# A change to a kernel

A Trainium2 kernel in raw Bass. Each change is traced through the code before it is run; then its result is given, and at the end why.

## The inputs

From the reference program:

~~~python
kernel_name = 'mk_decoder_preln_d1_seqx_r8_863f4c'
~~~

The reference program's inputs, by name, type and shape:

~~~text
x: float32 [64, 64, 128]
ctx_1024: float32 [64, 64, 128]
L0_attn_W_in: float32 [256, 128]
L0_attn_b_in: float32 [256]
L0_attn_W_s: float32 [128, 128]
L0_attn_b_s: float32 [128]
L0_attn_W_o: float32 [128, 128]
L0_attn_b_o: float32 [128]
L0_ffn_router_w: float32 [7, 128]
L0_ffn_routing_bias: float32 [7]
L0_ffn_sw1: float32 [352, 128]
L0_ffn_sw2: float32 [128, 352]
L0_ffn_sw3: float32 [352, 128]
L0_ffn_ew1: float32 [7, 352, 128]
L0_ffn_ew2: float32 [7, 128, 352]
L0_ffn_ew3: float32 [7, 352, 128]
~~~

## The kernel

This version passes the check below. Parts that the changes do not touch are left out, as marked.

~~~python
from contextlib import ExitStack
import numpy as np
import concourse.bass as bass
from concourse import mybir
F32 = mybir.dt.float32
F32R = mybir.dt.float32r
BF16 = mybir.dt.bfloat16
I32 = mybir.dt.int32
U32 = mybir.dt.uint32
ALU = mybir.AluOpType
ACT = mybir.ActivationFunctionType
AX_X = mybir.AxisListType.X
P = 128
NSEQ, T, D = 64, 64, 128
TOK = NSEQ * T
NT = TOK // P
CT = 4
NC = NT // CT
CW = CT * P
NE = 7
SH = NE
HID = 352
KC = 3
KW = [128, 128, HID - 256]
NS = (TOK - NE) // P + NE
NB4 = (NS + 2) // 4
ROW = D + 2
GT = 8
NG = NT // GT
CAP = TOK + P
TABLE = NE * CAP + (NS - NT) * P
EPS = 1e-5
BIG = 1e30
class Track:
    def __init__(self, sem):
        self.sem, self.n = sem, 0
    def __call__(self, ins, by=1):
        self.n += by
        ins.then_inc(self.sem, by)
        return (self.sem, self.n)
def after(eng, *marks):
    for m in marks:
        if m is not None:
            eng.wait_ge(m[0], m[1])
def program(nc, x, ctx, ctxT, w_gT, w_v, b_in, w_sT, b_s, w_oT, b_o, router, r_bias, w13, w2, out):
    pe, dve, act, pool, sp = nc.tensor, nc.vector, nc.scalar, nc.gpsimd, nc.sync
    stack = ExitStack()
    with stack:
        def sem(name):
            return stack.enter_context(nc.semaphore(name))
        def sb(name, shape, dt=F32, at=stack, side=None):
            return at.enter_context(nc.sbuf_tensor(name, shape, dt, side=side))
        pe_done, dve_done, act_done, pool_done = (Track(sem(n)) for n in ("pe_done", "dve_done", "act_done", "pool_done"))
        bank = [stack.enter_context(nc.psum_tensor(f"bank{i}", [P, 512], F32)) for i in range(8)]
        def load(eng, dst, src, name):
            s = sem(name)
            eng.dma_start(dst, src).then_inc(s, 16)
            return (s, 16)
        def rows(ap):
            return ap.rearrange("b t d -> (b t) d").rearrange("(n p) d -> p n d", p=P)
        dist = nc.dram_tensor("dist", [NSEQ, T, T], F32, kind="Internal").ap()
        routed = nc.dram_tensor("routed", [TABLE, ROW], F32, kind="Internal").ap()
        xr = sb("xr", [P, NT, D])
# ... lines 64 to 69 left out
        ident = sb("ident", [P, P])
# ... lines 71 to 76 left out
        BNR = 4
# ... lines 78 to 82 left out
        cn = sb("cn", [P, NT, D])
        middle = sb("middle", [P, NT])
        reach = sb("reach", [P, NT])
        def fetch_table(func):
            act_done(act.activation(scratch[:, :], ident[0:1, 0:1], func))
            after(act, (act_done.sem, act_done.n))
# ... lines 89 to 118 left out
        Q = NSEQ
        HT2 = T // 2
        RR = 4
        near = sb("near", [P, HT2, T], at=early, side="right")
        dd = sb("dd", [P, HT2, T], at=early, side="right")
        R = sb("R", [P, RR, T + 1])
        even = sb("even", [P, T], BF16)
        odd = sb("odd", [P, T], BF16)
        W = sb("W", [P, HT2 + 1])
        swap = sb("swap", [P, P])
        both = sb("both", [P, Q], BF16)
        crossing = sb("crossing", [P, T])
        mirror = sb("mirror", [P, 7])
        apart = sb("apart", [P, Q], BF16)
# ... lines 133 to 142 left out
        def moments(k, c, src_ready):
            g = len(bn_read) % BNR
            after(dve, src_ready, bn_read[-BNR] if len(bn_read) >= BNR else None)
            marks = [dve_done(dve.bn_stats(bn[:, g, t, :], xr[:, c * CT + t, :])) for t in range(CT)]
            for t in range(CT):
                after(dve, marks[t])
                m = dve_done(dve.bn_aggr(mvs[:, k, c * CT + t, :], bn[:, g, t, :]))
            bn_read.append(m)
            return m
        def rstd_of(k, c, m):
            s = slice(c * CT, (c + 1) * CT)
            after(dve, m)
            m = dve_done(dve.tensor_scalar(ve[:, k, s], mvs[:, k, s, 1], EPS, None, ALU.add))
            after(pool, m, m_half)
            return pool_done(pool.tensor_tensor(rstds[:, k, s], ve[:, k, s], half[:, s], ALU.pow))
        def ln_stats(k, c, src_ready):
            return rstd_of(k, c, moments(k, c, src_ready))
        def normalise(k, n, dst):
            return dve_done(dve.tensor_scalar(dst, xr[:, n, :], mvs[:, k, n, 0:1], rstds[:, k, n:n + 1], ALU.subtract, ALU.mult))
        with ExitStack() as st:
# ... lines 163 to 217 left out
            X_T, Z, SV, OUT, S_T, NORM, AB = bank[0:7]
            after(act, m_ident)
            fetch_table(ACT.Sigmoid)
            def keep_warm(count):
                for _ in range(count):
                    pe_done(pe.matmul(bank[7][:, :], warm[:, 0:P], warm[:, :], start=True, stop=True))
# ... lines 224 to 232 left out
            def fold_biases():
                after(act, m_w[3], m_w[4])
                act_done(act.mul(bias[:, 3:4], bias[:, 0:1], -1.0))
                m_nb = act_done(act.mul(bias[:, 4:5], bias[:, 2:3], -1.0))
                after(act, m_bin, m_nb)
                return act_done(act.activation(bias[:, 5:6], NORM[:, 0:1], ACT.Identity, bias=bias[:, 4:5], scale=-1.0))
# ... lines 239 to 242 left out
            SC = NSEQ // NC
            def fetch_distances(c, count=SC):
                sp.wait_ge(s_dist[c % 2], (c // 2 + 1) * 16)
                for u in range(2):
                    sp.dma_start(near[u * Q + c * SC:u * Q + c * SC + count, :, :],
                                 dist[c * SC:c * SC + count, u * HT2:(u + 1) * HT2, :]).then_inc(s_near, 16)
            def old(name, c):
                return hist.get((name, c))
            def mark(name, c, m):
                hist[(name, c)] = m
                return m
            def need(name, c):
                assert c < 0 or (name, c) in hist, (name, c)
                return hist.get((name, c))
            def span(c):
                return slice(c * CT, (c + 1) * CT)
            def stats_in(c):
                mark("mom0", c, moments(0, c, x_in[c]))
            def variance_in(c):
                mark("rstd", c, rstd_of(0, c, need("mom0", c)))
# ... lines 263 to 276 left out
            def gates_of(c):
                gate_of(c)
                value_of(c)
            def gate_of(c):
                b = c % 2
                after(pe, need("xnT", c), m_w[0], need("keep", c - 1))
                mark("Zp", c, pe_done(pe.matmul(Z[:, :], w_g[:, :], xnT[:, b, :], start=True, stop=True)))
            def value_of(c):
                b = c % 2
                after(pe, need("xnT", c), m_fold, need("tanh", c - 1))
                mark("SVp", c, pe_done(pe.matmul(SV[:, :], w_sv[:, :], xnT[:, b, :], start=True, stop=True)))
            def squash(c):
                squash_gate(c)
                squash_value(c)
            def squash_gate(c):
                b = c % 2
                after(act, need("Zp", c), need("scan", c - 2), m_bias)
                mark("keep", c, act_done(act.activation(keep[:, b, :], Z[:, :], ACT.Sigmoid, bias=bias[:, 3:4], scale=-1.0)))
            def squash_value(c):
                b = c % 2
                after(act, need("SVp", c))
                mark("tanh", c, act_done(act.activation(sv[:, b, :], SV[:, :], ACT.Tanh, bias=bias[:, 5:6], scale=-1.0)))
            def squares(c):
                b = c % 2
                after(act, cn_in[c], need("sq", c - 2))
                for t in range(CT):
                    m = act_done(act.activation(sq[:, b, t, :], cn[:, c * CT + t, :], ACT.Square, accum_out=norms[:, c, 1, t:t + 1]))
                mark("sq", c, m)
            def values(c):
                b = c % 2
                after(dve, need("keep", c), need("tanh", c))
                mark("gv", c, dve_done(dve.scalar_tensor_tensor(gv[:, b, :], keep[:, b, :], 1.0, sv[:, b, :], ALU.subtract, ALU.mult)))
            def scan_states(c):
                b = c % 2
                after(dve, need("gv", c))
                m = dve_done(dve.memset(keep[:, b, 0:CW:T], 0.0))
                after(dve, m, need("OUTp", c - 2))
                mark("scan", c, dve_done(dve.tensor_tensor_scan(h[:, b, :], keep[:, b, :], gv[:, b, :], 0.0, ALU.mult, ALU.add)))
            def project(c):
                b = c % 2
                o = OUT if c < NC - 1 else SV
                after(pe, m_bo2, need("x1", c - 1) if c < NC - 1 else need("tanh", c))
                pe_done(pe.matmul(o[:, :], one_r[:, :], bo_2[:, None, :].to_broadcast([P, CT, D]), start=True, stop=False, skip_group_check=True))
                after(pe, need("scan", c), m_w[5])
                for t in range(CT):
                    m = pe_done(pe.matmul(o[:, t * D:(t + 1) * D], h[:, b, t * P:(t + 1) * P], w_o[:, :], start=False, stop=True, skip_group_check=True))
                mark("OUTp", c, m)
            def joined(c):
                s = span(c)
                o = OUT if c < NC - 1 else SV
                after(dve, need("OUTp", c), need("xadd", c))
                mark("x1", c, dve_done(dve.tensor_tensor(xr[:, s, :], o[:, :].rearrange("p (t d) -> p t d", d=D), xr[:, s, :], ALU.add)))
            def state_stats(c):
                mark("mom1", c, moments(1, c, need("x1", c)))
# ... lines 331 to 346 left out
            def state_normed(c):
                b = c % 2
                own = 1 if c < NC - 2 else CT
                after(dve, need("rstd1", c), need("sTt", c - 2))
                for t in range(own):
                    mark("sn_dve", c, mark(("sn", t), c, normalise(1, c * CT + t, sn[:, b, t, :])))
                if own < CT:
                    after(act, need("shift1", c), need("sTt", c - 2))
                    for t in range(own, CT):
                        n = c * CT + t
                        mark("sn", c, act_done(act.activation(sn[:, b, t, :], xr[:, n, :], ACT.Identity, bias=shift1[:, b, t:t + 1], scale=rstds[:, 1, n:n + 1])))
            def state_turned(c):
                b = c % 2
                after(pe, need("sn_dve", c), need("sn", c) if c < NC - 2 else None, need("sT", c - 1))
                for t in range(CT):
                    m = pe_done(pe.transpose(S_T[:, t * P:(t + 1) * P], sn[:, b, t, :], ident[:, :]))
                m_t = mark("sTt", c, m)
                after(pe, need("halves", c), need("normT", c - 1), m_bias)
                m_nt = mark("normt", c, pe_done(pe.transpose(NORM[:, 0:P], halves[:, b, :].bitcast(F32), ident[:, :])))
                after(act, m_t, need("ABp", c - 2))
                mark("sT", c, act_done(act.mul(sT[:, b, :], S_T[:, :], -2.0)))
                after(act, m_nt)
                mark("normT", c, act_done(act.copy(normT[:, b, :], NORM[:, 0:P])))
            def last_turned():
                c, b = NC - 1, (NC - 1) % 2
                after(pe, need("sT", c - 1), need("x1", c - 1))
                for part in range(2):
                    o = (S_T, OUT)[part]
                    for t in range(2 * part, 2 * part + 2):
                        pe.wait_ge(*need(("sn", t), c))
                        m = pe_done(pe.transpose(o[:, t % 2 * P:(t % 2 + 1) * P], sn[:, b, t, :], ident[:, :]))
                    if part == 0:
                        after(pe, need("halves", c), need("normT", c - 1))
                        m_nt = mark("normt", c, pe_done(pe.transpose(NORM[:, 0:P], halves[:, b, :].bitcast(F32), ident[:, :])))
                    after(act, m, need("ABp", c - 2))
                    mark("sT", c, mark(("sT", part), c, act_done(act.mul(sT[:, b, 2 * part * P:2 * (part + 1) * P], o[:, 0:2 * P], -2.0))))
                    if part == 0:
                        after(act, m_nt)
                        mark("normT", c, act_done(act.copy(normT[:, b, :], NORM[:, 0:P])))
            def last_product():
                c, b = NC - 1, (NC - 1) % 2
                after(pe, m_pick, cT_in[c], need("xnT", c), need("keep", c))
                for part in range(2):
                    o = (X_T, Z)[part]
                    pe.wait_ge(*need(("sT", part), c))
                    for t in range(2 * part, 2 * part + 2):
                        a = slice(t * P, (t + 1) * P)
                        pe_done(pe.matmul(o[:, a], cT[:, c * CW + t * P:c * CW + (t + 1) * P], sT[:, b, a], start=True, stop=False, skip_group_check=True))
                        pe.wait_ge(*need("normT", c))
                        pe_done(pe.matmul(o[:, a], pick_r[:, 0, t, :], normT[:, b, :], start=False, stop=False, skip_group_check=True))
                        mark(("ABt", t), c, pe_done(pe.matmul(o[:, a], normT[:, b, :], pick_r[:, 1, t, :], start=False, stop=True, skip_group_check=True)))
            def product(c):
                b = c % 2
                after(pe, need("sT", c), need("normT", c), m_pick, cT_in[c], need("d2", c - 1))
                for t in range(CT):
                    a = slice(t * P, (t + 1) * P)
                    pe_done(pe.matmul(AB[:, a], cT[:, c * CW + t * P:c * CW + (t + 1) * P], sT[:, b, a], start=True, stop=False, skip_group_check=True))
                    pe_done(pe.matmul(AB[:, a], pick_r[:, 0, t, :], normT[:, b, :], start=False, stop=False, skip_group_check=True))
                    mark("ABp", c, pe_done(pe.matmul(AB[:, a], normT[:, b, :], pick_r[:, 1, t, :], start=False, stop=True, skip_group_check=True)))
            def evict(c):
                b = c % 2
                after(act, need("ABp", c))
                if c >= 2:
                    act.wait_ge(s_dist[b], c // 2 * 16)
                for q in range(2):
                    r = slice(q * T, (q + 1) * T)
                    m = mark("d2", c, act_done(act.activation(d2[r, b, :, :], AB[r, :].rearrange("p (t j) -> p t j", t=CT)[:, :, r], ACT.Relu)))
                if c:
                    fetch_distances(c - 1)
                after(sp, m)
                sp.dma_start(dist_rows[:, c * CT:(c + 1) * CT, :], d2[:, b, :, :]).then_inc(s_dist[b], 16)
            def evict_last_two():
# ... lines 419 to 421 left out
                for q in range(2):
                    r = slice(q * T, (q + 1) * T)
                    m = mark("d2", c, dve_done(dve.tensor_scalar(d2[r, b, :, :], AB[r, :].rearrange("p (t j) -> p t j", t=CT)[:, :, r], 0.0, None, ALU.max)))
                fetch_distances(c - 1)
# ... lines 426 to 429 left out
                for part in range(2):
                    o, two = (X_T, Z)[part], slice(2 * part, 2 * part + 2)
                    after(dve, need(("ABt", 2 * part + 1), c))
                    for q in range(2):
                        r = slice(q * T, (q + 1) * T)
                        left = o[r, :].rearrange("p (t j) -> p t j", t=CT)[:, two, r]
                        m = dve_done(dve.tensor_scalar(d2[r, b, two, :], left, 0.0, None, ALU.max))
# ... lines 437 to 457 left out
            after(act, m_one, m_bo)
            act_done(act.copy(one_r[:, :], one[:, :]))
            m_bohi = act_done(act.copy(bo_hi[:, :], bo[:, :]))
            squares(0)
            gates_of(1)
# ... lines 463 to 468 left out
            after(dve, m)
            m = dve_done(dve.tensor_scalar(bo_lo[:, :], bo_lo[:, :], ident[:, 1:2], None, ALU.mult))
            after(dve, m)
            m_bo2 = dve_done(dve.scalar_tensor_tensor(bo_2[:, :], bo_hi[:, :].bitcast(F32), ident[:, 0:1], bo_lo[:, :], ALU.mult, ALU.add))
            squares(1)
            for c in range(NC - 2):
# ... lines 475 to 488 left out
                if c == 0:
                    after(act, m_pick)
                    m_pick = act_done(act.copy(pick_r[:, :, :, :], pick[:, :, :, None].to_broadcast([P, 2, CT, P])))
                else:
                    state_turned(c - 1)
# ... lines 494 to 532 left out
        m1 = pool_done(pool.iota(prio_i[:, :], [[-1, NE]], base=NE, channel_multiplier=0))
        m2 = pool_done(pool.iota(i128_i[:, :], [[P, NT]], base=0, channel_multiplier=0))
        after(pool, m1)
        pool_done(pool.tensor_copy(prio[:, :], prio_i[:, :]))
# ... lines 537 to 558 left out
        m_tri = pool_done(pool.memset(fill[:, ROW - 1:ROW].bitcast(I32), 1 << 20))
        pool_done(pool.tensor_copy(swap[:, 0:Q], ident[:, Q:P]))
        pool_done(pool.tensor_copy(swap[:, Q:P], ident[:, 0:Q]))
        pool_done(pool.tensor_tensor(both[:, :], ident[:, 0:Q], ident[:, Q:P], ALU.add))
        m = pool_done(pool.tensor_scalar(crossing[:, :], iota_f[:, 0:T], 2.0, 1.0, ALU.mult, ALU.add))
        after(pool, m)
        m = pool_done(pool.tensor_scalar(crossing[Q:P, :], iota_f[Q:P, 0:T], -2.0, 2.0 * T - 1.0, ALU.mult, ALU.add))
        for k, (start, far) in enumerate(((1.0, -1.0), (0.0, 2.0 * T))):
            after(pool, m)
            m = pool_done(pool.memset(mirror[:, k:k + 1], start))
            after(pool, m)
            m = pool_done(pool.memset(mirror[Q:P, k:k + 1], far))
        after(pool, m)
        m = pool_done(pool.memset(mirror[:, 2:3], 0.5))
        after(pool, m)
        m = pool_done(pool.memset(mirror[:, 3:4], -0.5))
        for a in (1, 3):
            after(pool, m)
            m = pool_done(pool.memset(mirror[a * HT2:(a + 1) * HT2, 2:3], -0.5))
        for a in (1, 2, 3):
            after(pool, m)
            m = pool_done(pool.memset(mirror[a * HT2:(a + 1) * HT2, 3:4], (2 * T if a == 3 else T) - 0.5))
        after(pool, m)
        pool_done(pool.tensor_scalar(mirror[:, 4:5], mirror[:, 2:3], -0.5, None, ALU.mult))
        pool_done(pool.tensor_scalar(mirror[:, 5:6], mirror[:, 3:4], -1.0, None, ALU.mult))
        pool_done(pool.tensor_scalar(mirror[:, 6:7], mirror[:, 2:3], 0.5, None, ALU.mult))
        pool_done(pool.tensor_scalar(apart[:, :], both[:, :], -1.0, None, ALU.mult))
        pool_done(pool.tensor_copy(one_b[:, :], ident[:, :]))
        pool_done(pool.tensor_scalar(less_b[:, :], ident[:, :], -1.0, None, ALU.mult))
        pool_done(pool.memset(even_pad[:, 0:1], 0.0))
        m_mirror = pool_done(pool.tensor_copy(even_pad[:, 1:], even[:, :]))
        after(pool, m_mirror)
        loan = sb("loan", [P, NT, D])
        w13_hi = sb("w13_hi", [P, NE, 2 * HID], F32R)
        w13_lo = sb("w13_lo", [P, NE, 2 * HID], F32R)
        sh_hi = sb("sh_hi", [P, 2 * HID], F32R)
        sh_lo = sb("sh_lo", [P, 2 * HID], F32R)
        with ExitStack() as st:
            ROWS = [slice(0, 7), slice(7, 14), slice(14, 21), slice(21, 28), slice(28, 32)]
# ... lines 598 to 601 left out
            F = sb("F", [P, HT2, T + 1], BF16, at=st)
# ... lines 603 to 609 left out
            Wd = sb("Wd", [P, 2, 2, T], BF16, at=st)
            act_done(act.mul(minus_r[:, :], ident[:, :], -1.0))
            fetch_table(ACT.Sqrt)
            blocks = [slice(0, 2), slice(2, 6), slice(6, 14), slice(14, 32)]
            for e in (pe, dve, act, pool):
                after(e, *stage1_end)
# ... lines 616 to 622 left out
            for r in blocks:
                a = slice(r.start * T, r.stop * T)
                act_done(act.activation(ahead[0][:, a], ahead[1][:, a], ACT.Sqrt))
                m_dd.append(act_done(act.activation(back[0][:, a], back[1][:, ::-1][:, a], ACT.Sqrt)))
            after(sp, m_tri, m_dd[-1])
            m_rb = load(sp, rb[:, :], r_bias.rearrange("(a e) -> a e", a=1).broadcast_to([P, NE]), "l_rb")
            spare = routed[NE * CAP:, :].rearrange("(k p) r -> p k r", p=P)
            m_spare = load(sp, spare, fill[:, None, :].to_broadcast([P, NS - NT, ROW]), "spare_out")
            row_dd = [next((m_dd[k] for k, r in enumerate(blocks) if r.start == i), None) for i in range(HT2)]
            def keep_busy(count):
                for _ in range(count):
                    pe_done(pe.matmul(bank[5][:, :], warm[:, 0:P], warm[:, :], start=True, stop=True))
# ... lines 635 to 637 left out
            LOW, STOP, STEP = bank[2:5], bank[0:2], bank[6:8]
            weights = {}
            def pieces(flats, wide, loads):
                cuts = [slice(a, min(a + CW, loads[1] * wide)) for a in range(0, loads[1] * wide, CW)]
                return [tuple(f[:, a] for f in flats) + (loads[0][a.start // wide], loads[0][(a.stop - 1) // wide]) for a in cuts]
            PIECES = pieces((raw_flat, hi_flat, lo_flat), 2 * HID, (m_w13, NE))
            PIECES += pieces((w13_sh, sh_hi, sh_lo), 2 * HID, ({0: m_w13[SH]}, 1))
            def rest_bank(k):
                return LOW[k % len(LOW)][:, 0:PIECES[k][0].shape[1]]
            def high_part(k):
                raw, hi, lo, m1, m2 = PIECES[k]
                after(act, m1, m2)
                weights["hi", k] = act_done(act.copy(hi, raw))
                o = rest_bank(k)
                after(pe, m1, m2, weights.get(("lo", k - len(LOW))))
                pe_done(pe.matmul(o, ident[:, :], raw, start=True, stop=False))
                pe.wait_ge(*weights["hi", k])
                weights["rest", k] = pe_done(pe.matmul(o, minus_r[:, :], hi, start=False, stop=True))
            def low_part(k):
                act.wait_ge(*weights["rest", k])
                weights["lo", k] = act_done(act.copy(PIECES[k][2], rest_bank(k)))
            def gates(k):
                r = ROWS[k]
                after(act, m_nl[r.stop - 1], m_pads)
                m_gate[k] = act_done(act.mul(gate2[:, r, 1:], nl[:, r, :], 2.0 * T))
            def stops(k):
                r = ROWS[k]
                n = r.stop - r.start
                o = STOP[k % 2][:, 0:n * (T + 1)]
                after(pe, m_pads, m_mirror, m_F.get(k - 2))
                pe_done(pe.matmul(o, one_b[:, :], even_pad[:, None, :].to_broadcast([P, n, T + 1]), start=True, stop=False))
                after(pe, m_up[r.stop - 1])
                m_stop[k] = pe_done(pe.matmul(o, one_b[:, :], yu[:, r, :].rearrange("q i j -> q (i j)"), start=False, stop=True))
            def spread(k):
                r = ROWS[k]
                n = r.stop - r.start
                after(dve, m_stop[k], m_gate[k])
                flat = [a[:, r, :].rearrange("q i j -> q (i j)") for a in (F, gate2)]
                m_F[k] = dve_done(dve.tensor_tensor_scan(*flat, STOP[k % 2][:, 0:n * (T + 1)], 0.0, ALU.max, ALU.min))
            def step_by_tensor(k):
                r = ROWS[k]
                n = r.stop - r.start
                o = STEP[k % 2][:, 0:n * T]
                after(pe, m_F[k], m_dF.get(k - 2))
                pe_done(pe.matmul(o, one_b[:, :], F[:, r, 1:], start=True, stop=False))
                m = pe_done(pe.matmul(o, less_b[:, :], F[:, r, 0:T], start=False, stop=True))
                after(act, m)
                m_dF[k] = act_done(act.copy(dF[:, r, :].rearrange("q i j -> q (i j)"), o))
            def step_by_vector(k):
                r = ROWS[k]
                after(dve, m_F[k])
                m_dF[k] = dve_done(dve.tensor_tensor(dF[:, r, :], F[:, r, 1:], F[:, r, 0:T], ALU.subtract))
            gates_at = {r.stop: k for k, r in enumerate(ROWS)}
            stops_at = {r.stop: k for k, r in enumerate(ROWS) if r.stop < HT2}
            spread_at = {r.stop + 3: k for k, r in enumerate(ROWS) if r.stop < HT2}
            after(dve, m_pads, m_early)
            m_row = None
            SW, WT = bank[1], bank[0]
            split_at = {8: 0, 10: 1, 12: 2, 15: 3, 17: 4, 19: 5, 22: 6}
            first = len(split_at)
            step_at = {r.stop + 5: k for k, r in enumerate(ROWS) if r.stop + 5 <= HT2}
            for i in range(HT2 + 1):
                before, here = R[:, i % RR, :], R[:, (i + 1) % RR, :]
# ... lines 701 to 728 left out
                if i in step_at:
                    step_by_tensor(step_at[i])
            last = R[:, HT2 % RR, :]
            after(pe, m_row, m_mirror, m_F[len(ROWS) - 2])
            m_sw = pe_done(pe.matmul(SW[:, 0:T + 1], swap[:, :], last, start=True, stop=True))
            stops(len(ROWS) - 1)
            step_by_tensor(len(ROWS) - 2)
            after(dve, m_sw)
            m_turned = dve_done(dve.tensor_copy(meet[:, :], SW[:, T:0:-1]))
            after(dve, m_turned)
            m_meet = dve_done(dve.tensor_tensor(meet[:, :], meet[:, :], SW[:, T - 1::-1], ALU.min))
            after(dve, m_meet)
            m_total = dve_done(dve.tensor_tensor(total[:, :], last[:, 1:], meet[:, :], ALU.add))
            spread(len(ROWS) - 1)
            step_by_vector(len(ROWS) - 1)
            after(dve, m_total)
            m_least = dve_done(dve.tensor_reduce(least[:, :], total[:, :], AX_X, ALU.min))
            after(dve, m_least, m_mirror)
            m_slot = dve_done(dve.scalar_tensor_tensor(slot[:, :], total[:, :], least[:, :], crossing[:, :], ALU.is_le, ALU.mult))
            after(dve, m_slot)
            m_best = dve_done(dve.tensor_reduce(best[:, :], slot[:, :], AX_X, ALU.max))
            after(dve, m_best)
            m = dve_done(dve.tensor_scalar(W[:, HT2:HT2 + 1], best[:, :], mirror[:, 0:1], mirror[:, 1:2], ALU.mult, ALU.add))
            row_block = {r.stop - 1: k for k, r in enumerate(ROWS)}
            for i in range(HT2 - 1, 0, -1):
                after(dve, m, m_dF[row_block[i]] if i in row_block else None)
                m = dve_done(dve.scalar_tensor_tensor(junk[:, :], odd[:, :], W[:, i + 1:i + 2], dF[:, i, :], ALU.is_le, ALU.mult,
                                                      accum_out=W[:, i:i + 1]))
                if i % 2 == 0:
                    k = first + (HT2 - 2 - i) // 2
                    if k < len(PIECES):
                        high_part(k)
                    if first < k <= len(PIECES):
                        low_part(k - 1)
                if i == 16:
                    after(pe, m)
                    keep_busy(16)
            after(dve, m, m_wd)
            for k in range(2):
                dve_done(dve.tensor_copy(Wd[0:Q, k, :, 0:HT2], W[0:Q, None, k:k + HT2].to_broadcast([Q, 2, HT2])))
            for k in range(2):
                turned = W[Q:P, ::-1][:, k:k + HT2]
                m = dve_done(dve.tensor_copy(Wd[Q:P, k, :, HT2:T], turned[:, None, :].to_broadcast([Q, 2, HT2])))
            after(pe, m)
            lines = [Wd[:, k, :, :].rearrange("q a i -> q (a i)") for k in range(2)]
            pe_done(pe.matmul(WT[:, 0:Q], lines[0], both[:, :], start=True, stop=False))
            m_sum = pe_done(pe.matmul(WT[:, 0:Q], lines[1], both[:, :], start=False, stop=True))
            pe_done(pe.matmul(SW[:, 0:Q], lines[0], apart[:, :], start=True, stop=False))
            m_paths = pe_done(pe.matmul(SW[:, 0:Q], lines[1], both[:, :], start=False, stop=True))
            keep_busy(8)
            sums, gaps = (a[:, 0:Q].rearrange("p (n h) -> p n h", h=2) for a in (WT, SW))
            after(dve, m_sum)
            for h2 in range(2):
                r = slice(h2 * T, (h2 + 1) * T)
                m_mid = dve_done(dve.tensor_scalar(middle[r, :], sums[r, :, h2], mirror[r, 4:5], mirror[r, 5:6], ALU.mult, ALU.add))
            stage2_end = [m_paths] + [(t.sem, t.n) for t in (dve_done, act_done, pool_done)]
            after(dve, m_paths)
            for h2 in range(2):
                r = slice(h2 * T, (h2 + 1) * T)
                m_reach = dve_done(dve.tensor_scalar(reach[r, :], gaps[r, :, h2], mirror[r, 6:7], 0.125, ALU.mult, ALU.add))
        class Region:
            def __init__(self, a):
                self.flat, self.at = a[:, :, :].rearrange("p n d -> p (n d)"), 0
            def take(self, *shape, parts=P):
                n = int(np.prod(shape))
                a = self.flat[0:parts, self.at:self.at + n]
                self.at += n
                assert self.at <= NT * D
                names = " ".join("abc"[:len(shape)])
                return a.rearrange(f"p ({names}) -> p {names}", **dict(zip(names.split(), shape))) if len(shape) > 1 else a
        room = Region(loan)
        g = room.take(2, CW)
        y = room.take(4, D)
        lg, th, oh, key, t1 = (room.take(GT, NE) for _ in range(5))
        pm, km, first, sc, inv = (room.take(GT) for _ in range(5))
        total_e, cnt, te, ends = (room.take(NE) for _ in range(4))
        lt = room.take(NE, NT)
        ekc, skc = (room.take(NS, NE, parts=1) for _ in range(2))
        ekf, ekr, started_at = (room.take(NS, parts=1) for _ in range(3))
        mk = sb("mk", [P, 2, CT, P])
        early.close()
        xT = sb("xT", [P, TOK])
        pay = sb("pay", [P, NT, ROW])
        shift = sb("shift", [P, NT])
        xT_hi = sb("xT_hi", [P, 2, CW], F32R)
        xT_lo = sb("xT_lo", [P, 2, CW], F32R)
        XB = 12
        xs = sb("xs", [P, XB, ROW])
        h = sb("h_ffn", [P, 2, KC, CW])
        xs_hi = sb("xs_hi", [P, 2, P], F32R)
        xs_lo = sb("xs_lo", [P, 2, P], F32R)
        s_put, s_x3 = sem("s_put"), sem("x3_out")
        fetch_table(ACT.Silu)
        for e in (pe, dve, act, pool, sp):
            after(e, *stage2_end)
        m_id = pool_done(pool.iota(pay[:, :, ROW - 1:].bitcast(I32), [[P, NT], [1, 1]], base=0, channel_multiplier=1))
        ALIGN, X_T, RING, Y, ROUTE = bank[0], bank[2], (bank[3], bank[4], bank[5], bank[1]), bank[6], bank[7]
        NR = len(RING)
        RANK = ROUTE[:, 256:256 + NE * GT].rearrange("p (e n) -> p e n", n=GT)
        TOTAL = ROUTE[:, 384:384 + NE]
        OWN = 2
        def distance_to_middle(c):
            after(act, m_mid, m_iota, old("al", c - 2))
            for t in range(CT):
                mark(("abs", t), c, act_done(act.activation(mk[:, c % 2, t, :], iota_f[:, :], ACT.Abs,
                                                            bias=middle[:, c * CT + t:c * CT + t + 1])))
        def mask(c):
            dve.wait_ge(*m_reach)
            for t in range(CT):
                n = c * CT + t
                dve.wait_ge(*old(("abs", t), c))
                mark(("mask", t), c, dve_done(dve.tensor_scalar(mk[:, c % 2, t, :], mk[:, c % 2, t, :], reach[:, n:n + 1], None, ALU.is_le)))
        def align(c):
            after(pe, old("x2", c - 1))
            for t in range(CT):
                pe.wait_ge(*old(("mask", t), c))
                m = pe_done(pe.matmul(ALIGN[:, t * D:(t + 1) * D], mk[:, c % 2, t, :], cn[:, c * CT + t, :], start=True, stop=True))
            mark("al", c, m)
        def add_aligned(c):
            s = slice(c * CT, (c + 1) * CT)
            dve.wait_ge(*old("al", c))
            m = mark("x2", c, dve_done(dve.tensor_tensor(xr[:, s, :], ALIGN[:, :].rearrange("p (t d) -> p t d", d=D), xr[:, s, :], ALU.add)))
            m = mark("rstd", c, ln_stats(2, c, m))
            if c < OWN:
                return
            after(pool, m)
            m = pool_done(pool.tensor_tensor(shift[:, s], mvs[:, 2, s, 0], rstds[:, 2, s], ALU.mult))
            after(pool, m, m_minus)
            mark("shift", c, pool_done(pool.tensor_tensor(shift[:, s], shift[:, s], minus[:, s], ALU.mult)))
        def normed(c):
            if c < OWN:
                dve.wait_ge(*old("rstd", c))
                for t in range(CT):
                    m = normalise(2, c * CT + t, pay[:, c * CT + t, 0:D])
                mark("norm", c, m)
                return
            act.wait_ge(*old("shift", c))
            for t in range(CT):
                n = c * CT + t
                m = act_done(act.activation(pay[:, n, 0:D], xr[:, n, :], ACT.Identity, bias=shift[:, n:n + 1], scale=rstds[:, 2, n:n + 1]))
            mark("norm", c, m)
        def turned(c):
            after(pe, old("norm", c), old("xT", c - 1))
            for t in range(CT):
                m = pe_done(pe.transpose(X_T[:, t * P:(t + 1) * P], pay[:, c * CT + t, 0:D], ident[:, :]))
            mark("turned", c, m)
        def keep_turned(c):
            act.wait_ge(*old("turned", c))
            mark("xT", c, act_done(act.copy(xT[:, c * CW:(c + 1) * CW], X_T[:, :])))
        def three(o, left, right):
            (a_hi, a_lo), (b_hi, b_lo) = left, right
            pe.matmul(o, a_hi, b_hi, start=True, stop=False, skip_group_check=True)
            pe.matmul(o, a_hi, b_lo, start=False, stop=False, skip_group_check=True)
            return pe.matmul(o, a_lo, b_hi, start=False, stop=True, skip_group_check=True)
        def split_x(c):
            b, a = c % 2, slice(c * CW, (c + 1) * CW)
            after(act, old("xT", c), old("up", c - 2))
            m = mark("xT_hi", c, act_done(act.copy(xT_hi[:, b, :], xT[:, a])))
            after(dve, m)
            mark("xT_lo", c, dve_done(dve.tensor_tensor(xT_lo[:, b, :], xT[:, a], xT_hi[:, b, :].bitcast(F32), ALU.subtract)))
        def logits(c):
            after(pe, old("xT", c), m_rt, old("clip", c // 2 - 1) if c % 2 == 0 else old("pos", c // 2 - 1))
            for t in range(CT):
                k = (c % 2) * CT + t
                n = c * CT + t
                m = pe_done(pe.matmul(ROUTE[:, k * (NE + 1):(k + 1) * (NE + 1)], xT[:, n * P:(n + 1) * P], rt[:, :], start=True, stop=True))
            mark("logit", c, m)
        def chain(ins):
            m = dve_done(ins)
            after(dve, m)
            return m
        def over_e(a):
            return a[:, :, None].to_broadcast([P, GT, NE])
        def route(r):
            n = slice(r * GT, (r + 1) * GT)
            by_tile = picked[:, :, 1:].rearrange("p e n -> p n e")
            after(dve, old("logit", 2 * r + 1), m_rb, old("tanh", r - 1))
            lgp = ROUTE[:, 0:GT * (NE + 1)].rearrange("p (n e) -> p n e", e=NE + 1)[:, :, 0:NE]
            mark("clip", r, chain(dve.tensor_tensor(lg[:, :, :], lgp, rb[:, None, :].to_broadcast([P, GT, NE]), ALU.add)))
# ... lines 908 to 934 left out
            dve.wait_ge(*m_inv)
            mark("w", r, dve_done(dve.tensor_tensor(pay[:, n, D], pm[:, :], inv[:, :], ALU.mult)))
            mark("w_sh", r, dve_done(dve.tensor_scalar(w_sh[:, n], inv[:, :], 0.5, None, ALU.mult)))
            flat = [a[:, :, :].rearrange("p e n -> p (e n)") for a in (before_t, restart, picked)]
# ... lines 939 to 943 left out
            after(pe, m_scan, old("pos", r - 1))
            pe_done(pe.matmul(RANK, tri[:, :], picked[:, :, 1:], start=True, stop=False))
            m_rank = mark("rank", r, pe_done(pe.matmul(RANK, ones[:, :], before_t[:, :, 0:GT], start=False, stop=True)))
            yield
            dve.wait_ge(*m_rank)
# ... lines 949 to 952 left out
        def put_rows(count):
            for n in range(putting["next"], min(putting["next"] + count, NT)):
                if not old("pos", n // GT):
                    break
                after(pool, old("pos", n // GT), old("w", n // GT), old("norm", n // CT), m_id if n == 0 else None)
                pool.indirect_dma_start(routed, bass.IndirectOffsetOnAxis(ap=pos_i[:, n:n + 1], axis=0), pay[:, n, :], None,
                                        bounds_check=TABLE - 1).then_inc(s_put, 16)
                putting["next"] = n + 1
        free = {("ring", 3): m_reach}
        def down(o, pieces):
            for k, (hk, w) in enumerate(pieces):
                ins = pe.matmul(o, hk, w, start=(k == 0), stop=(k == KC - 1), skip_group_check=True)
            return ins
        def up(c, k):
            j, kw = c * KC + k, KW[k]
            b = c % 2
            xc = xT_hi[:, b, :], xT_lo[:, b, :]
            raw = xT[:, c * CW:(c + 1) * CW]
            a, u = (2 * j) % NR, (2 * j + 1) % NR
            wa = slice(k * P, k * P + kw)
            wu = slice(HID + k * P, HID + k * P + kw)
            if c == 0:
                after(pe, m_w13[SH], old("xT", c), free.get(("ring", a)))
                m_a = pe_done(pe.matmul(RING[a][0:kw, :], w13_sh[:, wa], raw, start=True, stop=True))
                after(pe, free.get(("ring", u)))
# ... lines 978 to 984 left out
            m_g = free[("ring", a)] = act_done(act.activation(g[0:kw, j % 2, :], RING[a][0:kw, :], ACT.Silu))
            return m_u, m_g
        def multiply(c, k, m_u, m_g):
            j, kw = c * KC + k, KW[k]
            u = (2 * j + 1) % NR
            after(dve, m_g, m_u, free.get(("h", c % 2)) if k == 0 else None)
            m = dve_done(dve.tensor_tensor(h[0:kw, c % 2, k, :], RING[u][0:kw, :], g[0:kw, j % 2, :], ALU.mult))
            free[("ring", u)] = free[("g", j % 2)] = m
            return m
        def down_all(c, m_h):
            after(pe, m_h, m_w2[SH], old("x3", c - 1))
            for t in range(CT):
                r = slice(t * P, (t + 1) * P)
                m = pe_done(down(Y[:, t * D:(t + 1) * D], [(h[0:KW[k], c % 2, k, r], w2_sb[0:KW[k], SH, k, :]) for k in range(KC)]))
            free[("h", c % 2)] = m
            return m
        def finish_x3(c, m_y):
            assert old("w_sh", c // 2)
            after(dve, m_y, old("w_sh", c // 2))
            for t in range(CT):
                n = c * CT + t
                m = dve_done(dve.scalar_tensor_tensor(xr[:, n, :], Y[:, t * D:(t + 1) * D], w_sh[:, n:n + 1], xr[:, n, :], ALU.mult, ALU.add))
            mark("x3", c, m)
        def store_x3(c):
            after(sp, old("x3", c))
            sp.dma_start(rows(out)[:, c * CT:(c + 1) * CT, :], xr[:, c * CT:(c + 1) * CT, :]).then_inc(s_x3, 16)
        def shared():
            for c in range(NC):
# ... lines 1013 to 1027 left out
                yield
                m_mid = multiply(c, 1, *last)
                yield
                last = up(c, 2)
# ... lines 1032 to 1035 left out
                yield
            finish_shared(m_mid, multiply(NC - 1, KC - 1, *last))
        s_x, s_xh, s_xT, s_a, s_u, s_g, s_h, s_t, s_hT, s_y, s_ys = (sem("tile_" + n) for n in
            ("x", "x_hi", "x_lo", "a", "u", "silu", "h", "turned", "hT", "y", "y_out"))
        s_xi = [sem(f"tile_in{k}") for k in range(XB)]
        s_o = [sem(f"tile_put{k}") for k in range(4)]
        X = [bank[7][:, CW - P:], bank[1][:, CW - P:]]
        def turn_x(s):
            pe.wait_ge(s_xi[s % XB], (s // XB + 1) * 16)
            pe.transpose(X[s % 2], xs[:, s % XB, 0:D], ident[:, :]).then_inc(s_x, 1)
        def high_x(s):
            act.wait_ge(s_x, s + 1)
            act.copy(xs_hi[:, s % 2, :], X[s % 2]).then_inc(s_xh, 1)
        def low_x(s):
            dve.wait_ge(s_xh, s + 1)
            dve.tensor_tensor(xs_lo[:, s % 2, :], X[s % 2], xs_hi[:, s % 2, :].bitcast(F32), ALU.subtract).then_inc(s_xT, 1)
        def finish_shared(m_mid, m_h):
            c, o = NC - 1, (Y, X_T, ALIGN, RING[1])
            after(pe, m_mid, m_w2[SH], old("x3", c - 1), old("xT", c), old("x2", c), free[("ring", 1)])
            for t in range(CT):
                r = slice(t * P, (t + 1) * P)
                for k in range(KC - 1):
                    pe.matmul(o[t][:, 0:D], h[0:KW[k], c % 2, k, r], w2_sb[0:KW[k], SH, k, :], start=(k == 0), stop=False, skip_group_check=True)
            after(pe, old("assigned", 0)[1])
            turn_x(0)
# ... lines 1061 to 1064 left out
            for t in order:
                r = slice(t * P, (t + 1) * P)
                m = mark(("y", t), c, pe_done(pe.matmul(o[t][:, 0:D], h[0:KW[k], c % 2, k, r], w2_sb[0:KW[k], SH, k, :], start=False, stop=True, skip_group_check=True)))
            free[("h", c % 2)] = m
            turn_x(1)
            high_x(1)
            dve.wait_ge(*old("w_sh", c // 2))
            for t in order:
                n = c * CT + t
                dve.wait_ge(*old(("y", t), c))
                m = mark(("x3", t), c, dve_done(dve.scalar_tensor_tensor(xr[:, n, :], o[t][:, 0:D], w_sh[:, n:n + 1], xr[:, n, :], ALU.mult, ALU.add)))
            mark("x3", c, m)
            low_x(1)
        def assign_tiles():
            after(pe, old("pos", NG - 1))
            m = pe_done(pe.matmul(TOTAL, ones[:, :], before_t[:, :, GT], start=True, stop=True))
            yield
            after(dve, m)
            m_end = chain(dve.tensor_copy(fill_at[:, 0:NE], TOTAL[0:1, :]))
            chain(dve.tensor_tensor(cnt[:, :], TOTAL, first_row[:, :], ALU.subtract))
            chain(dve.tensor_tensor(lt[:, :, :], i128[:, None, 0:NT].to_broadcast([P, NE, NT]), cnt[:, :, None].to_broadcast([P, NE, NT]), ALU.is_lt))
            chain(dve.tensor_reduce(te[:, :], lt[:, :, :], AX_X, ALU.add))
            chain(dve.tensor_tensor_scan(ends[:, :], onesf[:, 0:NE], te[:, :], 0.0, ALU.mult, ALU.add))
            chain(dve.tensor_tensor(ekc[:, :, :], ends[0:1, None, 0:NE].to_broadcast([1, NS, NE]),
                                    iota_f[0:1, 0:NS, None].to_broadcast([1, NS, NE]), ALU.is_le))
            yield
            chain(dve.tensor_reduce(ekr[:, :], ekc[:, :, :], AX_X, ALU.add))
            chain(dve.tensor_tensor(skc[:, :, :], ekc[:, :, :], te[0:1, None, 0:NE].to_broadcast([1, NS, NE]), ALU.mult))
            chain(dve.tensor_reduce(started_at[:, :], skc[:, :, :], AX_X, ALU.add))
            chain(dve.tensor_tensor(started_at[:, :], iota_f[0:1, 0:NS], started_at[:, :], ALU.subtract))
            chain(dve.scalar_tensor_tensor(started_at[:, :], ekr[:, :], float(CAP // P), started_at[:, :], ALU.mult, ALU.add))
            m_rows = chain(dve.tensor_scalar(rows_at[:, 0:NS], started_at[:, :], float(P), None, ALU.mult))
            yield
            chain(dve.tensor_reduce(ekf[:, :], ekc[:, :, 0:NE - 1], AX_X, ALU.add))
            chain(dve.tensor_scalar(up_at[:, 0:NS], ekf[:, :], float(2 * HID), None, ALU.mult))
            m_ek = chain(dve.tensor_scalar(down_at[:, 2:NS + 2], ekf[:, :], float(KC * D), None, ALU.mult))
            mark("assigned", 0, (m_end, m_rows, m_ek))
        def advance(gens):
            return [gen for gen in gens if next(gen, "end") != "end"]
        expert, routing, parts = shared(), {}, iter((1, 2, 1) * NC)
        def due():
            next(expert)
        def third():
            for _ in range(next(parts)):
                next(expert)
        def step(r):
            if 0 <= r < NG:
                next(routing[r], None)
        distance_to_middle(0)
        distance_to_middle(1)
        mask(0)
        align(0)
        add_aligned(0)
        mask(1)
        keep_busy(8)
        distance_to_middle(2)
        align(1)
        normed(0)
        add_aligned(1)
        mask(2)
        keep_busy(4)
        turned(0)
        keep_turned(0)
        distance_to_middle(3)
        normed(1)
        due()
        third()
        due()
        third()
        align(2)
        add_aligned(2)
        mask(3)
        turned(1)
        keep_turned(1)
        distance_to_middle(4)
        logits(0)
        due()
        third()
        align(3)
        logits(1)
        for turn in range(3, NC + 1):
            r, fresh = (turn - 3) // 2, turn % 2 == 1
            if turn < NC:
                add_aligned(turn)
            due()
            if turn + 1 < NC:
                mask(turn + 1)
            if fresh:
                routing[r] = route(r)
            step(r)
            put_rows(4)
            normed(turn - 1)
            if fresh:
                step(r)
            third()
            if turn + 2 < NC:
                distance_to_middle(turn + 2)
            if fresh:
                step(r)
            turned(turn - 1)
            keep_turned(turn - 1)
            if turn + 1 < NC:
                align(turn + 1)
            if fresh:
                step(r)
            due()
            third()
            logits(turn - 1)
# ... lines 1173 to 1186 left out
        step(last)
        put_rows(NT)
        assign = assign_tiles()
        due()
# ... lines 1191 to 1199 left out
        A, U, Y, HT = (bank[3], bank[0]), (bank[4], bank[5]), (bank[7], bank[1]), (bank[6], bank[2])
# ... lines 1201 to 1203 left out
        def sp_tiles():
# ... lines 1205 to 1213 left out
            for c in range(4, NC - 2):
                store_x3(c)
            sp.wait_ge(s_put, NT * 16)
            after(sp, m_rows, m_spare, *((s_end[e], 16) for e in range(NE)))
            for s in range(NS):
# ... lines 1219 to 1226 left out
        def pe_tiles():
# ... lines 1228 to 1230 left out
            for s in range(NS + 2):
# ... lines 1232 to 1261 left out
                if 1 <= s <= NS:
# ... lines 1263 to 1265 left out
                    for q in range(KC):
                        m = pe.transpose(HT[j][0:KW[q], q * P:(q + 1) * P], g[:, j, q * P:q * P + KW[q]], ident[:, :])
                    m.then_inc(s_t, 1)
        def act_tiles():
            for s in range(NS + 1):
# ... lines 1271 to 1281 left out
                if s >= 1:
                    act.wait_ge(s_t, s)
                    if s >= 3:
                        act.wait_ge(s_y, s - 2)
                    act.copy(h[:, j, 0:2, 0:P], HT[j][:, 0:2 * P].rearrange("p (k t) -> p k t", k=2))
                    act.copy(h[0:KW[2], j, 2, 0:P], HT[j][0:KW[2], 2 * P:3 * P]).then_inc(s_hT, 1)
        def dve_tiles():
            for s in range(NS + 2):
# ... lines 1290 to 1303 left out
        def pool_tiles():
            pool.wait_ge(s_x3, NC * 16)
            for s in range(NS):
                pool.wait_ge(s_ys, s + 1)
                pool.indirect_dma_start(out_rows, bass.IndirectOffsetOnAxis(ap=xs[:, s % XB, ROW - 1:ROW].bitcast(U32), axis=0),
                                        y[:, s % 4, :], None, bounds_check=TOK - 1, oob_is_err=False,
                                          compute_op=ALU.add).then_inc(s_o[s % 4], 16)
        after(pe, m_ek, *m_w2.values(), *(free[("ring", i)] for i in range(NR)), free[("h", 0)], free[("h", 1)])
# ... lines 1312 to 1318 left out
_OUTS = [((64, 64, 128), "float32")]
def kernel(**inputs):
# ... lines 1321 to 1339 left out
    }
    nc = _bacc.Bacc("TRN2", target_bir_lowering=False, num_devices=1)
    arrays, args = {}, []
    for name, a in args_np.items():
        a = _np.ascontiguousarray(a)
        arrays[f"in_{name}"] = a
        args.append(nc.dram_tensor(f"in_{name}", a.shape, _mybir.dt.from_np(a.dtype), kind="ExternalInput").ap())
    args.append(nc.dram_tensor("out_0", (64, 64, 128), _mybir.dt.float32, kind="ExternalOutput").ap())
    program(nc, *args)
    r = _run(nc, [arrays], core_ids=[0])
    return r.results[0]["out_0"]
~~~

## The check

Each version is built for the chip and then run in the instruction-level simulator with its race detector on. The run must end, and the outputs must be finite and agree with the reference within bounds. A version can fail by a data race, a semaphore race, a deadlock, NaN or inf, wrong values, a read of memory that it has not written, or a refusal by the build. The simulator fills memory that was never written with NaN and refuses most reads of bytes that still belong to an earlier tile.

## Change 1, to the kernel above

~~~diff
--- before.py
+++ after.py
@@ -771,21 +771,20 @@
                 m = dve_done(dve.tensor_copy(Wd[Q:P, k, :, HT2:T], turned[:, None, :].to_broadcast([Q, 2, HT2])))
             after(pe, m)
             lines = [Wd[:, k, :, :].rearrange("q a i -> q (a i)") for k in range(2)]
-            pe_done(pe.matmul(WT[:, 0:Q], lines[0], both[:, :], start=True, stop=False))
-            m_sum = pe_done(pe.matmul(WT[:, 0:Q], lines[1], both[:, :], start=False, stop=True))
-            pe_done(pe.matmul(SW[:, 0:Q], lines[0], apart[:, :], start=True, stop=False))
-            m_paths = pe_done(pe.matmul(SW[:, 0:Q], lines[1], both[:, :], start=False, stop=True))
+            def paired(o, firsts):
+                for h2 in range(2):
+                    r = slice(h2 * T, (h2 + 1) * T)
+                    pe_done(pe.matmul(o[r, 0:NT], lines[0][:, r], firsts[:, h2::2], start=True, stop=False))
+                    m = pe_done(pe.matmul(o[r, 0:NT], lines[1][:, r], both[:, h2::2], start=False, stop=True))
+                return m
+            m_sum = paired(WT, both)
+            m_paths = paired(SW, apart)
             keep_busy(8)
-            sums, gaps = (a[:, 0:Q].rearrange("p (n h) -> p n h", h=2) for a in (WT, SW))
             after(dve, m_sum)
-            for h2 in range(2):
-                r = slice(h2 * T, (h2 + 1) * T)
-                m_mid = dve_done(dve.tensor_scalar(middle[r, :], sums[r, :, h2], mirror[r, 4:5], mirror[r, 5:6], ALU.mult, ALU.add))
+            m_mid = dve_done(dve.tensor_scalar(middle[:, :], WT[:, 0:NT], mirror[:, 4:5], mirror[:, 5:6], ALU.mult, ALU.add))
             stage2_end = [m_paths] + [(t.sem, t.n) for t in (dve_done, act_done, pool_done)]
             after(dve, m_paths)
-            for h2 in range(2):
-                r = slice(h2 * T, (h2 + 1) * T)
-                m_reach = dve_done(dve.tensor_scalar(reach[r, :], gaps[r, :, h2], mirror[r, 6:7], 0.125, ALU.mult, ALU.add))
+            m_reach = dve_done(dve.tensor_scalar(reach[:, :], SW[:, 0:NT], mirror[:, 6:7], 0.125, ALU.mult, ALU.add))
         class Region:
             def __init__(self, a):
                 self.flat, self.at = a[:, :, :].rearrange("p n d -> p (n d)"), 0
@@ -859,7 +858,7 @@
             if c < OWN:
                 dve.wait_ge(*old("rstd", c))
                 for t in range(CT):
-                    m = normalise(2, c * CT + t, pay[:, c * CT + t, 0:D])
+                    m = mark(("norm", t), c, normalise(2, c * CT + t, pay[:, c * CT + t, 0:D]))
                 mark("norm", c, m)
                 return
             act.wait_ge(*old("shift", c))
@@ -1110,11 +1109,40 @@
         def step(r):
             if 0 <= r < NG:
                 next(routing[r], None)
+        HALF = (ALIGN, X_T), (slice(0, CT // 2), slice(CT // 2, CT))
+        def first_align():
+            for t in range(CT):
+                pe.wait_ge(*old(("mask", t), 0))
+                o = HALF[0][t // 2]
+                m = pe_done(pe.matmul(o[:, t * D:(t + 1) * D], mk[:, 0, t, :], cn[:, t, :], start=True, stop=True))
+                if t % 2 == 1:
+                    mark(("al", t // 2), 0, m)
+            mark("al", 0, m)
+        def first_add():
+            for k, s in enumerate(HALF[1]):
+                dve.wait_ge(*old(("al", k), 0))
+                o = HALF[0][k].rearrange("p (t d) -> p t d", d=D)
+                m = dve_done(dve.tensor_tensor(xr[:, s, :], o[:, s, :], xr[:, s, :], ALU.add))
+            mark("x2", 0, m)
+            mark("rstd", 0, ln_stats(2, 0, m))
+        def first_turned():
+            pe.wait_ge(*old("x2", 0))
+            for t in range(CT):
+                pe.wait_ge(*old(("norm", t), 0))
+                m = pe_done(pe.transpose(HALF[0][1 - t // 2][:, t * P:(t + 1) * P], pay[:, t, 0:D], ident[:, :]))
+                if t % 2 == 1:
+                    mark(("turned", t // 2), 0, m)
+        def keep_first_turned():
+            for k in range(2):
+                a = slice(k * 2 * P, (k + 1) * 2 * P)
+                act.wait_ge(*old(("turned", k), 0))
+                m = act_done(act.copy(xT[:, a], HALF[0][1 - k][:, a]))
+            mark("xT", 0, m)
         distance_to_middle(0)
         distance_to_middle(1)
         mask(0)
-        align(0)
-        add_aligned(0)
+        first_align()
+        first_add()
         mask(1)
         keep_busy(8)
         distance_to_middle(2)
@@ -1123,8 +1151,8 @@
         add_aligned(1)
         mask(2)
         keep_busy(4)
-        turned(0)
-        keep_turned(0)
+        first_turned()
+        keep_first_turned()
         distance_to_middle(3)
         normed(1)
         due()
~~~

### Trace

1. The diff, hunk by hunk.
 - Hunk 1: four [128 x 64] matmuls become eight with M = 64, through `paired`. They touch WT = bank 0, SW = bank 1, `lines`, `both`, `apart`, `middle` and `reach`. The four half-height `tensor_scalar` become two full-height ones.
 - Hunk 2: `normed` for c < OWN adds a mark `("norm", t)` per tile.
 - Hunk 3: adds `HALF`, `first_align`, `first_add`, `first_turned` and `keep_first_turned`, on ALIGN = bank 0, X_T = bank 2, `mk`, `cn`, `xr`, `pay` and `xT`. The first two replace `align(0)` and `add_aligned(0)`.
 - Hunk 4: `turned(0)` and `keep_turned(0)` become `first_turned()` and `keep_first_turned()`.

2. Does `paired` give the same values? NT = 4096/128 = 32 and Q = T = 64. Before, column 2n+h of WT held the product with `both[:, 2n+h]`, and rows r of half h2 read columns 2n+h2. Now `firsts[:, h2::2]` has 32 columns, column n being 2n+h2, and `lines[0][:, r]` supplies the 64 output rows.
 - h2 = 0 writes rows 0:64 and columns 0:32; h2 = 1 writes rows 64:128 and the same columns.
 - `middle[:, :]` is [128, 32] and reads `WT[:, 0:NT]`, all of it written. The arithmetic is the same, and `mirror[:, 4:5]` still supplies each partition's scalar.

3. Can the second `start=True` in one bank damage the first group? The Trainium skill's PSUM page says that the clear covers the bank times the 32-partition quadrants written. h2 = 0 takes quadrants 0 and 1; h2 = 1 takes quadrants 2 and 3. Group 0 has also already issued its `stop=True`. Start partitions 0 and 64 are legal column tile positions, and K is 128 in every case, so no two row tiles share a bank. No harm results.

4. Are the old readers of banks 0 and 1 finished? `after(pe, m)` waits for the last DVE copy into `Wd`, whose count lies above `spread(4)` (bank 0) and the `meet` ops (bank 1). The new DVE read of WT waits for `m_sum`, the last of its four matmuls, while PE goes on to bank 1 and then bank 5. The read of SW waits for `m_paths`. `stage2_end` is formed after the `m_mid` op, so the later ALIGN writes wait for the WT read. `free[("ring", 3)] = m_reach` still guards bank 1. This hunk holds.

5. `first_align` by hand: t = 0, 1 write ALIGN columns 0:256, and `("al", 0)` is marked at t = 1. t = 2, 3 write X_T columns 256:512, and `("al", 1)` is marked at t = 3. Bank 2 was LOW[0], read by ACT in `low_part`; `stage2_end` holds the full ACT count and PE waited for it. `mark("al", 0, m)` carries the t = 3 mark, and the key `("al", 0)` passed as a name is stored as `(("al", 0), 0)`, distinct from `("al", 0)`.

6. `first_add`: k = 0 waits for `("al", 0)` and reads ALIGN tiles 0:2 while PE writes bank 2, which is another bank. k = 1 waits for `("al", 1)` and reads X_T tiles 2:4. `x2` of chunk 0 is the second add's mark, and the DVE count of that mark includes the first. `moments` waits for it. The call `HALF[0][k].rearrange(...)` acts on the tensor handle, not on `[:, :]`; the printed lines do not show whether the handle accepts it, and the verdict does not rest on it.

7. `align(1)` waits `old("x2", 0)` and `("mask", t)` of chunk 1, then writes all of ALIGN, columns 0:512. Those sums belong to chunk 1 until `add_aligned(1)` reads `ALIGN[:, :]` on DVE and marks `x2` for chunk 1.

8. `first_turned` by hand. PE's order is: `first_align`, `keep_busy(8)`, `align(1)`, `keep_busy(4)`, `first_turned`. Its outputs are `HALF[0][1 - t // 2]`:
 - t = 0, 1: X_T, columns 0:256.
 - t = 2, 3: ALIGN, columns 256:512.
 The question is whether anything holds the ALIGN transposes until chunk 1's sums have been read.
 Its waits are `pe.wait_ge(*old("x2", 0))`, already met before `align(1)`, and `pe.wait_ge(*old(("norm", t), 0))`.

9. Which DVE instruction does `("norm", t)` stand for? DVE's order there is: `mask(1)`, `normed(0)` (four normalises), then `add_aligned(1)`, whose add waits for `al` of chunk 1. With the fourth normalise at DVE count N, `x2` of chunk 1 is N + 1. PE waits for at most N, and for only N - 1 before the t = 2 transpose. `keep_busy(4)` has no wait and writes bank 5. So PE may write ALIGN columns 256:384 while the fourth normalise is still running, and 384:512 right as the add starts. The add reads those columns in the same bank and the same quadrants.

10. Could another wait order the pair indirectly? `align(2)` waits for `x2` of chunk 1, but it is issued later on PE. The four ACT-side waits in `keep_first_turned` concern only the reads of the transposes. Before the change, `turned(0)` wrote only X_T, so no such wait was needed. Nothing printed closes the gap: a PE write and a DVE read of bank 0 are unordered. The PSUM page counts TensorE writing and VectorE reading one bank and quadrant together as a collision; if the transpose lands earlier, chunk 1's tiles 2 and 3 receive transposed data.

11. The remaining places. `keep_first_turned` waits for `("turned", k)` and copies X_T 0:256 and ALIGN 256:512 into xT 0:512; the columns match. `align(2)` rewrites ALIGN only after the first `due()`. The body of `shared` is partly left out, but `up(0, 0)` makes PE wait for `xT` of chunk 0. `turned(1)` also waits for `xT` of chunk 0 before it reuses X_T.

12. Weighing: the bank split, the first align and the first add hold. The fault met first is the t = 2, 3 transposes into ALIGN with no wait for `x2` of chunk 1, against the read in `add_aligned(1)`. It is unordered on every schedule, so the race detector should report it. Wrong values would only follow from the same fault. The forecast is a data race on PSUM bank 0.

Verdict before the run: it fails with a data race (chance of passing: 4 in 100).

### Result

The version failed with a data race.

~~~text
PsumBankConflict: PSUM bank conflict (core 0): PE WRITE(bank0) and the earlier DVE READ(bank0) both use PSUM bank 0, partitions 0-31, and nothing orders them: the earlier instruction is DVE instruction #433 and engine PE is only synchronized with DVE instructions through #431.
Prior Instruction I-2229 : DVE TensorTensor wait:S[pe_done]>=372 out=[dt.float32@xr_set+512:[[4096, 128], [1, 512]]] in=[dt.float32@bank0_set:[[512, 128], [1, 512]], dt.float32@xr_set+512:[[4096, 128], [1, 512]]] op=AluOpType.add  update:S[dve_done]++1
Current Instruction I-2268 :  PE Matmult wait:S[dve_done]>=431 out=[dt.float32@bank0_set+256:[[512, 128], [1, 128]]] in=[dt.float32@ident_set:[[128, 128], [1, 128]], dt.float32@pay_set+260:[[4160, 128], [1, 128]]] start_tensor_calc=True stop_tensor_calc=True is_transpose=True tile_size=(128, 128) tile_position=(0, 0)  update:S[pe_done]++1
~~~

## Trying a fix

Steps 8 to 10 found it. DVE #433 is chunk 1's add in `add_aligned(1)`; #431 is the third normalise, the wait before the t = 2 transpose into `bank0_set+256`. A repair that leaves these transposes in ALIGN must hold them until `x2` of chunk 1.

~~~diff
--- before.py
+++ after.py
@@ -1130,4 +1130,6 @@
             for t in range(CT):
                 pe.wait_ge(*old(("norm", t), 0))
+                if t == CT // 2:
+                    pe.wait_ge(*old("x2", 1))
                 m = pe_done(pe.transpose(HALF[0][1 - t // 2][:, t * P:(t + 1) * P], pay[:, t, 0:D], ident[:, :]))
                 if t % 2 == 1:
~~~

The wait puts both ALIGN transposes after the add's read, and leaves the X_T transposes free. `add_aligned(1)` is emitted earlier, so the mark exists; its add waits only for PE work issued before, so no deadlock arises. The remaining risk is `align(2)` rewriting ALIGN after the ACT copy: it rests on `up(0, 0)`, whose wait names `xT` of chunk 0. Chance of passing: 90 in 100.

The patched version passed the check.

The passing run confirms that the wait on `x2` of chunk 1 closes the reported race, and shows no second fault in the simulator; the patched version was not run on a chip. The patch cures the fault. It rules out only wrong orders: on PE both ALIGN transposes come after `align(1)`, whose sums the add must still read. That `up(0, 0)` protects the ACT copy from `align(2)` remains a guess at left-out lines.

## Why change 1 failed

The rule that decides is in the message and on the Trainium skill's PSUM page: a PE write and a DVE read of one bank and quadrant must be ordered. Before the change `turned(0)` wrote X_T alone, so it needed no wait for a reader of ALIGN; `align` has its own wait, `old("x2", c - 1)`.

By the PSUM page a chip would be harmed when the accesses overlap: `PSUM_COLLISION` and wrong reads. A transpose landing before the add would also replace chunk 1's sums (not run).

The trace in hindsight. The forecast was right, and step 9 decided it.

Step 10 is false in "The four ACT-side waits in `keep_first_turned`": `for k in range(2)` gives two. The argument there does not depend on it.

Step 6 left open whether `HALF[0][k].rearrange(...)` works on a handle. The build and the run past that line, and the patched version, settle that it does. The passing run also reports no fault in `paired` (steps 2 to 4) under the simulator.

To carry over. When a transpose or matmul is moved to another PSUM bank, list the accesses that other engines make to that bank in the same quadrants, before and after the new write, and check that each is ordered against it, by a wait of its own or through other waits. Here the missing order was after the add that `x2` of chunk 1 marks; waiting for the transpose's own inputs did not give it.
